# A change to a kernel

A Trainium2 kernel in raw Bass. Each change is traced through the code before it is run; then its result is given, and at the end why.

## The inputs

From the reference program:

~~~python
kernel_name = 'mk_adaln_d1_jaxref_r8_ad3f20'
_drawn_inputs = setup_inputs
def setup_inputs(seed: int=0):
    np.random.seed(seed)
    _w = jnp.asarray
    def _L0_attn_setup():
        import jax, jax.numpy as jnp
        import numpy as np
        NUM_HEADS = 16
        LN_EPS = 1e-05
        key = jax.random.key(seed)
        ks = jax.random.split(key, 5)
        B, S, E = (4, 128, 128)
        x = jax.random.normal(ks[0], (B, S, E), dtype=jnp.float32)
        Wq = jax.random.normal(ks[1], (E, E), dtype=jnp.float32) * E ** (-0.5)
        Wk = jax.random.normal(ks[2], (E, E), dtype=jnp.float32) * E ** (-0.5)
        Wv = jax.random.normal(ks[3], (E, E), dtype=jnp.float32) * E ** (-0.5)
        Wo = jax.random.normal(ks[4], (E, E), dtype=jnp.float32) * E ** (-0.5)
        gamma = jnp.ones((E,), dtype=jnp.float32)
        beta = jnp.zeros((E,), dtype=jnp.float32)
        return {'x': x, 'Wq': Wq, 'Wk': Wk, 'Wv': Wv, 'Wo': Wo, 'gamma': gamma, 'beta': beta}
    _L0_attn_in = _L0_attn_setup()
    def _L0_ffn_setup():
        import jax, jax.numpy as jnp
        import numpy as np
        E, K = (8, 2)
        key = jax.random.key(seed)
        ks = jax.random.split(key, 5)
        B, S, H, I = (2, 128, 128, 512)
        scale_h = 1.0 / np.sqrt(H)
        scale_i = 1.0 / np.sqrt(I)
        return {'hidden_states': jax.random.normal(ks[0], (B, S, H), jnp.float32), 'conf_w': jax.random.normal(ks[1], (E, H), jnp.float32) * 0.1 * scale_h, 'conf_b': jnp.zeros((E,), jnp.float32), 'gate_w': jax.random.normal(ks[2], (E, I, H), jnp.float32) * scale_h, 'up_w': jax.random.normal(ks[3], (E, I, H), jnp.float32) * scale_h, 'down_w': jax.random.normal(ks[4], (E, H, I), jnp.float32) * scale_i, 'wealth': jnp.ones((E,), jnp.float32)}
    _L0_ffn_in = _L0_ffn_setup()
    _L0_c = _w((lambda *s: np.random.randn(*s).astype(np.float32) * 0.05)(8, 128))
    _L0_wmod = _w((lambda *s: np.random.randn(*s).astype(np.float32) * 0.05)(128, 6 * 128) * 128 ** (-0.5))
    _d = {'L0_attn_x': _L0_attn_in['x'], 'L0_attn_Wq': _L0_attn_in['Wq'], 'L0_attn_Wk': _L0_attn_in['Wk'], 'L0_attn_Wv': _L0_attn_in['Wv'], 'L0_attn_Wo': _L0_attn_in['Wo'], 'L0_attn_gamma': _L0_attn_in['gamma'], 'L0_attn_beta': _L0_attn_in['beta'], 'L0_ffn_conf_w': _L0_ffn_in['conf_w'], 'L0_ffn_conf_b': _L0_ffn_in['conf_b'], 'L0_ffn_gate_w': _L0_ffn_in['gate_w'], 'L0_ffn_up_w': _L0_ffn_in['up_w'], 'L0_ffn_down_w': _L0_ffn_in['down_w'], 'L0_ffn_wealth': _L0_ffn_in['wealth'], 'L0_c': _L0_c, 'L0_wmod': _L0_wmod}
    _x0 = _d['L0_attn_x']
    _d['L0_attn_x'] = jax.random.normal(jax.random.fold_in(jax.random.key(seed), 1), (8, 512, 128), dtype=_x0.dtype)
    del _x0
    return _d
def setup_inputs(seed=0):
    import zlib
    import numpy as np
    out = dict(_drawn_inputs(seed))
    spreads = {'L0_attn_gamma': (1.0, 0.2),
     'L0_attn_beta': (0.0, 0.33),
     'L0_ffn_conf_b': (0.0, 0.1),
     'L0_ffn_wealth': (1.0, 0.2)}
    factors = {}
    for name, (base, spread) in spreads.items():
        noise = np.random.default_rng([zlib.crc32(name.encode()), seed]).standard_normal(out[name].shape)
        drawn = base * np.exp(spread * noise) if base else spread * noise
        out[name] = jnp.asarray(drawn.astype(out[name].dtype))
    for name, factor in factors.items():
        out[name] = (out[name] * factor).astype(out[name].dtype)
    return out
~~~

## The kernel

This version passes the check below. Parts that the changes do not touch are left out, as marked.

~~~python
from contextlib import ExitStack
import concourse.bass as bass
from concourse import mybir
ALU = mybir.AluOpType
ACT = mybir.ActivationFunctionType
AX = mybir.AxisListType
F32 = mybir.dt.float32
BF16 = mybir.dt.bfloat16
I32 = mybir.dt.int32
P = 128
B = 8
S = 512
E = 128
H = 16
D = E // H
TB = S // P
G = 4
J = H // G
NT = B * TB
PARTS = 3
MPARTS = 2
KROWS = D * PARTS * PARTS
KALL = MPARTS + KROWS
TRIO = 3
KMASK = KALL + -(-P // TRIO)
SPAN = 50
FAINT = -24
PAT = 64
STEPS = B * G
SOFTMAX_SCALE = float(D) ** -0.5
EPS = 1e-5
BIG = -1.0e30
NAT = 11
UNITS = 10
NBANKS, TBANKS = 4, 2
CHUNKS = (0, 1, 3, 2)
NX = 8
FF = 512
FC = FF // P
REGION = B * S + P
ROW = 132
TOK = B * S
FTILES = (2 * TOK) // P + NX - 1
PAIR = 2 * TB
YROWS = 2 * TOK + 2 * NX * P + TB
XROWS = NX * REGION + NX * P
U = 6
TURNS = -(-FTILES // U)
LAST = FTILES - U * (TURNS - 1)
LINKS = 27
HEAD = 5
FULL_B = 5
# ... lines 53 to 64 left out
def exp_blocks(u):
    if u < J:
        return [(0, u, 0)]
    if u < 2 * J:
        return [(0, u - J, 1), (384, u - J, 3)]
    return [(0, 2 * (u - 2 * J), 2), (256, 2 * (u - 2 * J) + 1, 2)]
def probs_block(sb):
    return {0: (0, 512, J), 1: (512 * J, 512, 2 * J), 3: (512 * J + 384, 512, 2 * J), 2: (1024 * J, 256, UNITS)}[sb]
def freed_by(unit, units, banks):
    return banks if unit >= banks else units - max(u for u in range(units) if u % banks == unit) + unit
def adaln_attention_moe(nc, x, cT, wmod, wqT, wkT, wvT, woT, gamma, beta,
                        confT, conf_b, wealth, gateT, upT, downT, out):
    qd = nc.dram_tensor("q_parts_dram", [B * E, PARTS, PARTS, S], BF16, kind="Internal").ap()
    kd = nc.dram_tensor("k_parts_dram", [B * E, PARTS, PARTS, S], BF16, kind="Internal").ap()
    xd = nc.dram_tensor("dispatched", [XROWS, ROW], F32, kind="Internal").ap()
    yd = nc.dram_tensor("expert_out", [YROWS, E], F32, kind="Internal").ap()
    with ExitStack() as ctx:
        def sb(name, shape, dt=F32):
            return ctx.enter_context(nc.sbuf_tensor(name, shape, dt))
        sems = {}
        def sem(name):
            sems[name] = ctx.enter_context(nc.semaphore(name))
            return sems[name]
        psN = ctx.enter_context(nc.psum_tensor("psN", [P, NBANKS, 512], F32))
        psT = ctx.enter_context(nc.psum_tensor("psT", [P, TBANKS, 512], F32))
        psO = ctx.enter_context(nc.psum_tensor("psO", [P, 512], F32))
        psM = ctx.enter_context(nc.psum_tensor("psM", [P, 512], F32))
# ... lines 92 to 274 left out
        def h_bank(b):
            return psT[:, 0] if isinstance(b, int) and b == B - 2 else psM
        def rows_of(b):
            return rows_last if isinstance(b, int) and b == B - 1 else rows
        yp = [probs[:, b // 4, b % 4 * 2 * TB * E:(b % 4 + 1) * 2 * TB * E].rearrange("p (k n e) -> p k n e", k=2, n=TB)
              for b in range(B)]
        def slots_of(b):
            return slots_last if isinstance(b, int) and b == B - 1 else slots
        passed = {e: sem(f"passed_{e}") for e in ("sp", "pe", "dve", "pool")}
        def hold(name, eng, s, value):
            eng.wait_ge(s, value)
            if not isinstance(value, int):
                eng.sem_inc(passed[name], 1)
        def step_at(b, g, n):
            return b + (g + n) // G, (g + n) % G
        def has_earlier(b):
            return not (isinstance(b, int) and b == 0)
        def there(b, g, n):
            return not isinstance(b, int) or 0 <= G * b + g + n < STEPS
        def has_batch(b):
            return not isinstance(b, int) or 0 <= b < B
        EARLY = 4
        LATER = {0: 4, 1: 5, 2: 6, 4: 7}
        def all_steps(step):
            for s in range(STEPS):
                step(s // G, s % G)
        def pairs_in(eng, first):
            for u in range(U):
                eng.wait_ge(y_out[u], 16 * (TURNS if u < LAST else TURNS - 1))
            for b in range(first, B, 2):
                eng.dma_start(yp[b].rearrange("p k n e -> p (k n e)"),
# ... lines 306 to 309 left out
        def _(sp):
            def x_load(b):
                sp.dma_start(xall[:, b], x[b].rearrange("(n p) e -> p n e", p=P)).then_inc(x_in[b], 16)
# ... lines 313 to 325 left out
            def parts_out(b, parts, ready, dst):
                hold("sp", sp, ready, b + 1)
                for i in range(PARTS):
                    sp.dma_start(dst(bass.ds(b * E, E), i), parts[:]).then_inc(qk_out, 16)
            def q_out(b):
                parts_out(b, qparts, q_parts, lambda rows, i: qd[rows, :, i, :])
            def k_out(b):
                parts_out(b, kparts, k_parts, lambda rows, i: kd[rows, i, :, :])
            def stacks_in(b, g):
                sp.dma_start(qst[g][0:MPARTS].rearrange("p j (n t) -> p (j n) t", t=P),
                             zero_b[0:MPARTS].unsqueeze(1).broadcast_to([MPARTS, J * TB, P])).then_inc(st_in[g], 16)
                for dst, src in ((qst[g], qd), (kst[g], kd)):
                    sp.dma_start(dst[MPARTS:KALL], src[bass.ds(b * E + g * J * D, J * D)]
                                 .rearrange("(j d) a b t -> (d a b) j t", j=J)).then_inc(st_in[g], 16)
            def max_rows(b, g):
                hold("sp", sp, m_row, 4 * b + g + 1)
                for a in range(MPARTS):
                    sp.dma_start(qst[g][a:a + 1].rearrange("p j (n t) -> p (j n) t", t=P),
                                 mrow[a * J * TB:(a + 1) * J * TB, :]).then_inc(m_in[g], 16)
            def step(b, g):
                if there(b, g, -1) and there(b, g, 3):
                    if g == 1:
                        hold("sp", sp, qk_out, 96 * (b + 2))
                    hold("sp", sp, t_full, UNITS * (4 * b + g))
                    stacks_in(*step_at(b, g, 3))
                if there(b, g, 1):
                    max_rows(*step_at(b, g, 1))
                if g == 0 and has_batch(b + 1):
# ... lines 354 to 409 left out
        @block.tensor
        def _(pe):
            bank = [None]
            def take(free=None):
                if bank[0] is not None:
                    pe.wait_ge(*bank[0])
                bank[0] = free
            def nat(b, g, k):
                if k == 0:
                    pe.wait_ge(st_in[g], 48 * (b + 1))
                ago = freed_by(k, NAT, NBANKS)
                if not (isinstance(b, int) and NAT * (4 * b + g) + k < ago):
                    pe.wait_ge(nat_done, NAT * (4 * b + g) + k + 1 - ago)
                for col, j, tb, w in nat_blocks(k):
                    if tb:
                        pe.matmul(psN[:, k % NBANKS, col:col + w - P], qst[g][0:KALL, j, tb * P:(tb + 1) * P],
                                  kst[g][0:KALL, j, 0:w - P], start=True, stop=True)
                    mm = pe.matmul(psN[:, k % NBANKS, col + w - P:col + w], qst[g][0:KMASK, j, tb * P:(tb + 1) * P],
                                   kst[g][0:KMASK, j, w - P:w], start=True, stop=True)
                mm.then_inc(nat_full, 1)
            def scores(b, g, u):
                if u == 0:
                    pe.wait_ge(m_in[g], 16 * MPARTS * (b + 1))
                ago = freed_by(u, UNITS, TBANKS)
                if not (isinstance(b, int) and UNITS * (4 * b + g) + u < ago):
                    pe.wait_ge(exp_done, UNITS * (4 * b + g) + u + 1 - ago)
                for col, j, blk in exp_blocks(u):
                    if blk < TB - 1:
                        pe.matmul(psT[:, u % TBANKS, col + P:col + S - P * blk], kst[g][0:KALL, j, blk * P:(blk + 1) * P],
                                  qst[g][0:KALL, j, (blk + 1) * P:S], start=True, stop=True)
                    mm = pe.matmul(psT[:, u % TBANKS, col:col + P], kst[g][0:KMASK, j, blk * P:(blk + 1) * P],
                                   qst[g][0:KMASK, j, blk * P:(blk + 1) * P], start=True, stop=True)
                mm.then_inc(t_full, 1)
            def values(b, g, c):
                if c == 0:
                    if g == 0:
                        pe.wait_ge(v_ready, b + 1)
                    if not (isinstance(b, int) and b == 0 and g == 0):
                        pe.wait_ge(oT_ready, 4 * b + g)
                blk = CHUNKS[c]
                base, stride, units = probs_block(blk)
                pe.wait_ge(exp_done, UNITS * (4 * b + g) + units)
                w = S - P * blk
                for j in range(J):
                    o = base + stride * j
                    mm = pe.matmul(psO[32 * j:32 * j + 32, blk * P:S], vaug[:, blk, g * J + j, :],
                                   probs[:, g % 2, o:o + w], start=(c == 0), stop=(c == TB - 1))
                mm.then_inc(pv_done, 1)
            def turn_values(b, g):
                take((og_done, 4 * b + g + 1))
                pe.wait_ge(oT_ready, 4 * b + g + 1)
                for n in range(TB):
                    mm = pe.transpose(psM[:, n * P:(n + 1) * P], oT[:, n * P:(n + 1) * P], identf[:])
                mm.then_inc(og_full, 1)
            def turn_max(b, g):
                take((m_row, 4 * b + g + 1))
                hold("pe", pe, m_parts, 4 * b + g + 1)
                pe.transpose(psM[:].bitcast(BF16)[0:MPARTS * J * TB, 0:P], mparts[:].rearrange("p a j n -> p (a j n)"),
                             identb[:]).then_inc(mT_full, 1)
            def turn_x(b):
                take((hT_ready, b + 1))
                pe.wait_ge(xn_ready, b + 1)
                for n in range(TB):
                    mm = pe.transpose(psM[:, n * P:(n + 1) * P], xn[:, n, :], identf[:])
                mm.then_inc(xT_full, 1)
            def project_q(b):
                take((q_r1, b + 1))
                pe.matmul(psM[:], wq[:], hT[:], start=True, stop=True).then_inc(q_full, 1)
            def project_k(b):
                take((k_r1, b + 1))
                pe.matmul(psM[:], wk[:], hT[:], start=True, stop=True).then_inc(k_full, 1)
            def project_v(b):
                take((v_tmp, b + 1))
                for n in range(TB):
                    mm = pe.matmul(psM[:, n * P:(n + 1) * P], hT[:, n * P:(n + 1) * P], wv[:], start=True, stop=True)
                mm.then_inc(v_full, 1)
            def turn_attn(b):
                take((lnT_ready, b + 1))
                pe.wait_ge(onn_ready, b + 1)
                for n in range(TB):
                    mm = pe.transpose(psM[:, n * P:(n + 1) * P], onn[:, n, :], identf[:])
                mm.then_inc(lnT_full, 1)
            def project_o(b):
                take((proj_ready, b + 1))
                for n in range(TB):
                    mm = pe.matmul(psM[:, n * P:(n + 1) * P], lnT[:, n * P:(n + 1) * P], wo[:], start=True, stop=True)
                mm.then_inc(wo_full, 1)
            def spread(b, bank):
                pe.matmul(bank, rowsel[:, b, :], mod8[:].rearrange("p i e -> p (i e)"),
                          start=True, stop=True).then_inc(bc_full, 1)
            def turn_h(b):
                if h_bank(b) is psM:
                    take((h2T_ready, b + 1))
                pe.wait_ge(h2_ready, b + 1)
                for n in range(TB):
                    mm = pe.transpose(h_bank(b)[:, n * P:(n + 1) * P], rows_of(b)[:, n, 0:E], identf[:])
                mm.then_inc(h2T_full, 1)
            def experts(b):
                if h_bank(b) is psM:
                    take((z_ready, b + 1))
                else:
                    pe.wait_ge(h2T_ready, b + 1)
                pe.matmul(h_bank(b)[:, 0:TB * NX], onesrow[:], confb[:].unsqueeze(1).broadcast_to([1, TB, NX]),
                          start=True, stop=False)
                for n in range(TB):
                    mm = pe.matmul(h_bank(b)[:, n * NX:(n + 1) * NX], h2T[:, n * P:(n + 1) * P], conf_w[:],
                                   start=False, stop=(n == TB - 1))
                mm.then_inc(z_full, 1)
            def rank(b):
                if h_bank(b) is psM:
                    take((r_chain, LINKS * b + 21))
                else:
                    pe.wait_ge(z_ready, b + 1)
                pe.wait_ge(taken_chain, 5 * b + 6)
                pe.matmul(h_bank(b)[:, 0:TB * NX], before_t[:], both[:].rearrange("p n e -> p (n e)"), start=True, stop=False)
                pe.matmul(h_bank(b)[:, 0:TB * NX], ones[:], taken[:, 0:TB].rearrange("p n e -> p (n e)"),
                          start=False, stop=True).then_inc(slot_full, 1)
            def count_head():
                take((head_counted, 1))
                pe.wait_ge(taken_chain, 5 * FULL_B + 1)
                pe.matmul(psM[:, 0:NX], ones[:], taken[:, TB], start=True, stop=True).then_inc(count_full, 1)
            def count_all():
                take()
                pe.wait_ge(taken_chain, 5 * B + 1)
                pe.matmul(psM[:, 0:NX], ones[:], taken[:, TB], start=True, stop=True).then_inc(count_full, 1)
            def step(b, g):
                for k in range(NAT):
                    if there(b, g, 2):
                        nat(*step_at(b, g, 2), k)
                    if k < UNITS:
                        scores(b, g, k)
                    if k == 1 and g == 2 and has_batch(b - 2):
                        rank(b - 2)
                    if k == 2 and g == 2 and has_batch(b - 1):
                        turn_attn(b - 1)
                    if k == (3 if g == 2 else 2) and there(b, g, -2):
                        turn_values(*step_at(b, g, -2))
                    if k == (5 if g == 2 else 4) and there(b, g, 1):
                        turn_max(*step_at(b, g, 1))
                    if k == 3 and there(b, g, -1):
                        values(*step_at(b, g, -1), 2)
                        values(*step_at(b, g, -1), 3)
                    if k == 10:
                        values(b, g, 0)
                        values(b, g, 1)
                    if isinstance(b, int) and k == 9 and 4 * b + g in LATER:
                        take((bc_ready, LATER[4 * b + g] + 1))
                        spread(LATER[4 * b + g], psM[:])
                    if g == 3 and has_batch(b + 2):
                        if k == 8:
                            turn_x(b + 2)
                        if k == 10:
                            project_q(b + 2)
                    if g == 0 and has_batch(b - 2):
                        if k == 8:
                            turn_h(b - 2)
                        if k == 10:
                            experts(b - 2)
                    if has_batch(b + 1):
                        if g == 0 and k == 5:
                            project_k(b + 1)
                        if g == 1 and k == 6:
                            project_v(b + 1)
                    if has_batch(b - 1):
                        if g == 2 and k == 7:
                            project_o(b - 1)
                    if (b, g, k) == (B - 1, 0, 6):
                        count_head()
            pe.wait_ge(wm_in, 16)
            pe.wait_ge(c_silu, 1)
            take((modT_ready, 1))
            for i in range(2):
                mm = pe.matmul(psM[:, i * B:(i + 1) * B], wm[:, i * E:(i + 1) * E], csil[:], start=True, stop=True)
            mm.then_inc(modT_full, 1)
            take((mod8_chain, 1))
            pe.matmul(psM[0:B, :], csil[:], wm[:, 2 * E:6 * E], start=True, stop=True).then_inc(mod8_full, 1)
            pe.wait_ge(ident_ready, 2)
            pe.wait_ge(w_in, 96)
            turn_x(0)
            pe.wait_ge(hT_ready, 1)
            project_q(0)
            project_k(0)
            project_v(0)
            pe.wait_ge(mod8_ready, 2)
            for b in range(EARLY):
                if b >= TBANKS:
                    pe.wait_ge(bc_ready, b - TBANKS + 1)
                spread(b, psT[:, b % TBANKS])
            pe.wait_ge(ones_in, 16)
            for k in range(NAT):
                nat(0, 0, k)
            turn_max(0, 0)
            for k in range(NAT):
                nat(0, 1, k)
            pe.wait_ge(bc_ready, EARLY)
            turn_x(1)
            project_q(1)
            pe.wait_ge(fc_in, 48)
            pe.wait_ge(f_const, 2)
            all_steps(step)
            L = B - 1
            turn_values(L, 2)
            for c in range(2, TB):
                values(L, 3, c)
            def between(j):
                if j == 0:
                    turn_values(L, 3)
                if j == 3:
                    turn_attn(L)
                    turn_h(L - 1)
                if j == 4:
                    project_o(L)
                if j == 5:
                    experts(L - 1)
                if j == 9:
                    turn_h(L)
                if j == 10:
                    rank(L - 1)
                    experts(L)
                if j == 15:
                    rank(L)
                if j == 17:
                    count_all()
            def turn_in(i, u):
                j, par = U * i + u, u % 2
                pe.wait_ge(xg_in[u], 16 * (i + 1))
                if not (isinstance(i, int) and j == 0):
                    pe.wait_ge(xgT_ready, j)
                pe.transpose(psX, xg[u][:, 0:E], identf[:]).then_inc(xgT_full, 1)
            def gate_up(i, u):
                j, par = U * i + u, u % 2
                pe.wait_ge(xgT_ready, j + 1)
                pe.wait_ge(ew_ready, j + 1)
                if not (isinstance(i, int) and j < 2):
                    pe.wait_ge(hh_ready, j - 1)
                for half, bank, full in ((0, psG, g_full), (1, psU, u_full)):
                    for c in range(FC):
                        mm = pe.matmul(bank[par][:, c * P:(c + 1) * P], ew[par][:, half, c * P:(c + 1) * P], xgT[par],
                                       start=True, stop=True)
                    mm.then_inc(full, 1)
            def down(i, u):
                j, par = U * i + u, u % 2
                e = pe.value_load(tile_w_i[0:1, bass.ds(j, 1)], min_val=0, max_val=NX - 1)
                pe.wait_ge(hh_ready, j + 1)
                if not (isinstance(i, int) and j == 0):
                    pe.wait_ge(y_ready, j)
                for c in range(FC):
                    mm = pe.matmul(psY, hh[par][:, c * P:(c + 1) * P], down_w[:, bass.ds(e, 1), c, :],
                                   start=(c == 0), stop=(c == FC - 1))
                mm.then_inc(y_full, 1)
            def at(i, u):
                return i + u // U, u % U
            def turn(i, last=False):
                for u in range(LAST if last else U):
                    if not (last and u == LAST - 1):
                        turn_in(*at(i, u + 1))
                    gate_up(i, u)
                    down(*at(i, u - 1))
            pe.wait_ge(tiles_ready, 1)
            pe.wait_ge(exp_done, UNITS * STEPS)
            turn_in(0, 0)
            for j in range(N1):
                turn_in(*divmod(j + 1, U))
                gate_up(*divmod(j, U))
                between(j)
                if j > 0:
                    down(*divmod(j - 1, U))
            pe.wait_ge(tiles_ready, 2)
            with pe.Fori(HEAD, TURNS - 1) as i:
                turn(i)
            turn(TURNS - 1, last=True)
            down(TURNS - 1, LAST - 1)
        @block.scalar
        def _(act):
            act.wait_ge(c_in, 16)
            nc.scalar.activation(cse[:], cs[:], ACT.Exp, scale=-1.0).then_inc(c_exp, 1)
            def q_pattern(g):
                nc.scalar.activation(qst[g][PAT:P].rearrange("p j (n t) -> p (j n) t", t=P),
                                     qpat[PAT:P].unsqueeze(1).broadcast_to([P - PAT, J * TB, P]), ACT.Copy
                                     ).then_inc(qpat_set, 1)
# ... lines 690 to 719 left out
            def shift_in(b):
                act.wait_ge(xT_full, b + 1)
                nc.scalar.activation(hT[:], psM[:], ACT.Identity, scale=modT[:, 1, bass.ds(b, 1)],
                                     bias=modT[:, 0, bass.ds(b, 1)]).then_inc(hT_ready, 1)
            def high(b, full, parts, done):
                act.wait_ge(full, b + 1)
                if not (isinstance(b, int) and b == 0):
                    act.wait_ge(qk_out, 96 * b)
                nc.scalar.activation(parts[:, 0, :], psM[:], ACT.Copy).then_inc(done, 1)
            def keep_v(b):
                act.wait_ge(v_full, b + 1)
                if not (isinstance(b, int) and b == 0):
                    act.wait_ge(v_ready, b)
                nc.scalar.activation(vtmp[:].rearrange("p n h d -> p (n h d)"), psM[:], ACT.Copy).then_inc(v_tmp, 1)
            def place_v(b):
                act.wait_ge(v_tmp, b + 1)
                if isinstance(b, int) and b == 0:
                    act.wait_ge(vaug_set, 2)
                else:
                    act.wait_ge(pv_done, 16 * b)
                nc.scalar.activation(vaug[:, :, :, 0:D], vtmp[:], ACT.Copy).then_inc(v_ready, 1)
            def keep_max(b, g):
                act.wait_ge(mT_full, 4 * b + g + 1)
                s = 4 * b + g
                if not (isinstance(b, int) and s == 0):
                    pb, pg = (b, g - 1) if g else (b - 1, G - 1)
                    act.wait_ge(m_in[pg], 16 * MPARTS * (pb + 1))
                nc.scalar.activation(mrow[:], psM[:].bitcast(BF16)[0:MPARTS * J * TB, 0:P], ACT.Copy).then_inc(m_row, 1)
            def exps(b, g, u):
                act.wait_ge(t_full, UNITS * (4 * b + g) + u + 1)
                if u == 0 and not (isinstance(b, int) and 4 * b + g < 2):
                    act.wait_ge(pv_done, 16 * b + 4 * g - 4)
                nc.scalar.activation(probs[:, g % 2, 512 * u:512 * (u + 1)], psT[:, u % TBANKS, :], ACT.Exp,
                                     scale=SOFTMAX_SCALE).then_inc(exp_done, 1)
            def keep_values(b, g):
                act.wait_ge(pv_done, 16 * b + 4 * g + 4)
                if not (isinstance(b, int) and 4 * b + g < 1):
                    act.wait_ge(og_full, 4 * b + g)
                nc.scalar.activation(oT[:], psO[:], ACT.Copy).then_inc(oT_ready, 1)
            def keep_attn(b):
                act.wait_ge(lnT_full, b + 1)
                nc.scalar.activation(lnT[:], psM[:], ACT.Identity, scale=gam[:, 0:1], bias=bet[:, 0:1]
                                     ).then_inc(lnT_ready, 1)
            def keep_spread(b, bank):
                act.wait_ge(bc_full, b + 1)
                nc.scalar.activation(modbc[:, b].rearrange("p i e -> p (i e)"), bank, ACT.Copy).then_inc(bc_ready, 1)
            def keep_h(b):
                act.wait_ge(h2T_full, b + 1)
                if has_earlier(b):
                    act.wait_ge(z_full, b)
                nc.scalar.activation(h2T[:], h_bank(b)[:], ACT.Copy).then_inc(h2T_ready, 1)
            def keep_z(b):
                act.wait_ge(z_full, b + 1)
                if has_earlier(b):
                    act.wait_ge(r_chain, LINKS * (b - 1) + 1 if isinstance(b, int) else LINKS * b)
                nc.scalar.activation(en[:].rearrange("p n e -> p (n e)"), h_bank(b)[:, 0:TB * NX], ACT.Exp, scale=-1.0
                                     ).then_inc(z_ready, 1)
            def exp_bids(b):
                act.wait_ge(r_chain, LINKS * b + 16)
                nc.scalar.activation(edbid[:], dbid[:], ACT.Exp).then_inc(ed_ready, 1)
            def step(b, g):
                for k in range(NAT):
# ... lines 782 to 787 left out
                    if isinstance(b, int) and k == 9 and 4 * b + g in LATER:
                        keep_spread(LATER[4 * b + g], psM[:])
                    if k == 4 and there(b, g, -1):
                        keep_values(*step_at(b, g, -1))
                    if g == 0 and k == 5 and has_earlier(b):
                        place_v(b)
                    if k == (5 if g == 2 else 4) and there(b, g, 1):
                        keep_max(*step_at(b, g, 1))
                    if g == 1 and k >= 7 and has_batch(b - 1):
# ... lines 797 to 836 left out
            L = B - 1
# ... lines 838 to 861 left out
            def silu(i, u):
                j, par = U * i + u, u % 2
                act.wait_ge(g_full, j + 1)
                if not (isinstance(i, int) and j < 2):
                    act.wait_ge(hh_ready, j - 1)
                nc.scalar.activation(sg[par], psG[par], ACT.Silu).then_inc(sg_ready, 1)
            def at(i, u):
                return i + u // U, u % U
            def turn(i, last=False):
                for u in range(LAST if last else U):
                    if not (last and u == LAST - 1):
                        keep_weights(*at(i, u + 1))
                    silu(i, u)
# ... lines 875 to 896 left out
        def _(dve):
            V = nc.vector
            def k_pattern(g):
                V.tensor_copy(kst[g][PAT:P].rearrange("p j (n t) -> p (j n) t", t=P),
                              kpat[PAT:P].unsqueeze(1).broadcast_to([P - PAT, J * TB, P])).then_inc(kpat_set, 1)
# ... lines 902 to 907 left out
            def stats(src, s6, chain, tiles):
                for n in tiles:
                    V.bn_stats(s6[:, n, :], src[:, n, :]).then_inc(chain, 1)
            def mean_var(s6, m2, chain, b, used):
                if used is not None and has_earlier(b):
                    hold("dve", dve, used, b)
                hold("dve", dve, chain, 8 * b + 4)
                for n in range(TB):
                    V.bn_aggr(m2[:, n, :], s6[:, n, :]).then_inc(chain, 1)
            def norm(src, m2, rs, dst, done, tiles):
                for n in tiles:
                    last = V.tensor_scalar(dst[:, n, :], src[:, n, :], m2(n), rs(n), ALU.subtract, ALU.mult)
                if TB - 1 in tiles:
                    last.then_inc(done, 1)
            def x_stats(b):
                dve.wait_ge(x_in[b], 16)
                if b > 0:
                    dve.wait_ge(st_chain, 8 * b)
                stats(xall[:, b], st, st_chain, range(TB))
                mean_var(st, mv[:, b], st_chain, b, None)
            def x_norm(b, tiles=range(TB)):
                if 0 in tiles and has_earlier(b):
                    hold("dve", dve, xT_full, b)
                norm(xall[:, b], lambda n: mv[:, bass.ds(b, 1), n, 0], lambda n: rstd[:, bass.ds(b, 1), n],
                     xn, xn_ready, tiles)
            def max_high(b, g):
                s = 4 * b + g
                hold("dve", dve, nat_done, NAT * (4 * b + g + 1))
                if not (isinstance(b, int) and s == 0):
                    hold("dve", dve, mT_full, s)
                nc.vector.tensor_reduce(mparts[:, 0], negm[:, g % 2].unsqueeze(3), axis=AX.X, op=ALU.max).then_inc(m_chain, 1)
            def max_low(b, g):
                hold("dve", dve, m_chain, 4 * b + g + 1)
                nc.vector.tensor_tensor(mparts[:, 1], negm[:, g % 2], mparts[:, 0], ALU.subtract).then_inc(m_parts, 1)
            def middle(b, res, parts, r1, mid):
                hold("dve", dve, r1, b + 1)
                nc.vector.tensor_copy(parts[:, 1, :], res[:]).then_inc(mid, 1)
            def residue(b, hi, parts, res, done, split):
                dve.wait_ge(hi, b + 1)
                if not (isinstance(b, int) and b == 0):
                    dve.wait_ge(split, b)
                nc.vector.tensor_tensor(res[:], psM[:], parts[:, 0, :], ALU.subtract).then_inc(done, 1)
            def maxima(b, g, k):
                dve.wait_ge(nat_full, NAT * (4 * b + g) + k + 1)
                if k == 0 and not (isinstance(b, int) and 4 * b + g < 2):
                    hold("dve", dve, m_parts, 4 * b + g - 1)
                blocks = nat_blocks(k)
                w = blocks[0][3]
                dst = negm[:, g % 2, blocks[0][1]:blocks[-1][1] + 1, blocks[0][2]]
                src = psN[:, k % NBANKS, 0:w * len(blocks)].rearrange("p (h s) -> p h s", s=w)
                nc.vector.tensor_reduce(dst, src, axis=AX.X, op=ALU.max, negate=True).then_inc(nat_done, 1)
            def normalise(b, g):
                dve.wait_ge(og_full, 4 * b + g + 1)
                v = psM[:].rearrange("p (n j c) -> p n j c", n=TB, j=J)
                nc.vector.reciprocal(rec[:], v[:, :, :, D]).then_inc(og_rec, 1)
                dve.wait_ge(og_rec, 4 * b + g + 1)
                if g == 0 and has_earlier(b):
                    hold("dve", dve, onn_ready, b)
                nc.vector.tensor_tensor(on[:, :, g * J * D:(g + 1) * J * D].rearrange("p n (j d) -> p n j d", j=J),
                                        v[:, :, :, 0:D], rec[:].unsqueeze(3).broadcast_to([P, TB, J, D]),
                                        ALU.mult).then_inc(og_done, 1)
            def gate_out(b):
                dve.wait_ge(wo_full, b + 1)
                if not (isinstance(b, int) and b == 0):
                    dve.wait_ge(x1_ready, b)
                nc.vector.tensor_tensor(proj[:], psM[:].rearrange("p (n e) -> p n e", n=TB),
                                        modbc[:, b, 0:1, :].broadcast_to([P, TB, E]), ALU.mult).then_inc(proj_ready, 1)
            def h_stats(b, tiles):
                hold("dve", dve, x1_ready, b + 1)
                stats(xall[:, b], st2, sr_chain, tiles)
            def over(ap, shape):
                return ap.unsqueeze(2).broadcast_to(shape)
            grid = [P, TB, NX]
            def route(b, i):
                def done(n):
                    hold("dve", dve, r_chain, LINKS * b + n)
                def last(ins):
                    ins.then_inc(r_chain, 1)
                slot = h_bank(b)[:, 0:TB * NX].rearrange("p (n e) -> p n e", n=TB)
                if i == 0:
                    hold("dve", dve, z_ready, b + 1)
                    last(V.tensor_scalar_add(t2[:], en[:], 1.0))
                if i == 1:
                    done(1)
                    last(V.reciprocal(t3[:], t2[:]))
                if i == 2:
                    done(2)
                    last(V.tensor_tensor(bids[:], t3[:], wealth_bc[:].unsqueeze(1).broadcast_to(grid), ALU.mult))
                for at, src, pick, best, rk in ((3, bids, first, best1, rank1), (9, masked_b, second, best2, rank2)):
                    if i == at:
                        done(at)
                        last(V.tensor_reduce(best[:], src[:], axis=AX.X, op=ALU.max))
                    if i == at + 1:
                        done(at + 1)
                        last(V.tensor_tensor(t2[:], src[:], over(best[:], grid), ALU.is_equal))
                    if i == at + 2:
                        done(at + 2)
                        last(V.tensor_tensor(t3[:], t2[:], pri[:].unsqueeze(1).broadcast_to(grid), ALU.mult))
                    if i == at + 3:
                        done(at + 3)
                        last(V.tensor_reduce(rk[:], t3[:], axis=AX.X, op=ALU.max))
                    if i == at + 4:
                        done(at + 4)
                        last(V.tensor_tensor(pick[:], t3[:], over(rk[:], grid), ALU.is_equal))
                if i == 8:
                    done(8)
                    last(V.scalar_tensor_tensor(out=masked_b[:], in0=first[:], scalar=BIG, in1=bids[:],
                                                op0=ALU.mult, op1=ALU.add))
                if i == 14:
                    done(14)
                    last(V.tensor_tensor(both[:], first[:], second[:], ALU.add))
                if i == 15:
                    done(15)
                    last(V.tensor_tensor(dbid[:], best2[:], best1[:], ALU.subtract))
                if i == 16:
                    hold("dve", dve, h2_ready, b + 1)
                    last(V.tensor_scalar(rows_of(b)[:, :, C_E0], rank1[:], -1.0, float(NX), ALU.mult, ALU.add))
                if i == 17:
                    last(V.tensor_copy(rows_of(b)[:, :, C_TOK], tok[:, bass.ds(TB * b, TB)]))
                if i == 18:
                    hold("dve", dve, ed_ready, b + 1)
                    last(V.tensor_scalar_add(wsum[:], edbid[:], 1.0))
                if i == 19:
                    hold("dve", dve, slot_full, b + 1)
                    last(V.tensor_tensor(t2[:], first[:], slot, ALU.mult))
                if i == 20:
                    last(V.tensor_tensor(t3[:], second[:], slot, ALU.mult))
                if i == 21:
                    done(19)
                    last(V.reciprocal(wfirst[:], wsum[:]))
                if i == 22:
                    done(20)
                    last(V.tensor_reduce(slotf[:, 0], t2[:], axis=AX.X, op=ALU.add))
                if i == 23:
                    done(21)
                    last(V.tensor_reduce(slotf[:, 1], t3[:], axis=AX.X, op=ALU.add))
                if i == 24:
                    done(22)
                    last(V.tensor_copy(rows_of(b)[:, :, C_W0], wfirst[:]))
                if i == 25:
                    last(V.tensor_tensor(rows_of(b)[:, :, C_W1], edbid[:], wfirst[:], ALU.mult))
                if i == 26:
                    done(24)
                    last(V.tensor_copy(slots_of(b)[:], slotf[:]))
            def step(b, g):
                for k in range(NAT):
                    if isinstance(b, int) and (b, k) == (0, 5) and g < 2:
                        x_stats(6 + g)
                    if has_batch(b - 2):
                        if g == 1 and k <= 8:
                            route(b - 2, 2 * k)
                        if g == 2 and k == 1:
                            route(b - 2, 18)
                        if g == 2 and k == 2:
                            route(b - 2, 21)
                        if g == 2 and k == 3:
                            route(b - 2, 24)
                            route(b - 2, 25)
                    if there(b, g, 2):
                        maxima(*step_at(b, g, 2), k)
                    if has_batch(b - 2):
                        if g == 1 and k <= 8:
                            route(b - 2, 2 * k + 1)
                        if g == 2 and k == 1:
                            route(b - 2, 19)
                            route(b - 2, 20)
                        if g == 2 and k == 2:
                            route(b - 2, 22)
                            route(b - 2, 23)
                        if g == 2 and k == 3:
                            route(b - 2, 26)
                    if k == 0 and there(b, g, 1):
                        max_high(*step_at(b, g, 1))
                    if k == 1 and there(b, g, 1):
                        max_low(*step_at(b, g, 1))
                    if k == (3 if g == 2 else 2) and there(b, g, -2):
                        normalise(*step_at(b, g, -2))
                    if g == 3 and has_batch(b - 1):
                        if k == 3:
                            h_stats(b - 1, (0, 1))
                        if k == 4:
                            h_stats(b - 1, (2, 3))
                        if k == 5:
                            mean_var(st2, mv2, sr_chain, b - 1, rsr_ready)
                    if g == 0 and has_batch(b + 1):
                        if k == 0 and has_earlier(b):
                            residue(b + 1, q_hi, qparts, qres, q_r1, q_parts)
                        if k == 2 and has_earlier(b):
                            middle(b + 1, qres, qparts, q_r1, q_mid)
                        if k == 6:
                            residue(b + 1, k_hi, kparts, kres, k_r1, k_parts)
                        if k == 7:
                            middle(b + 1, kres, kparts, k_r1, k_mid)
                    if has_batch(b - 1):
                        if g == 1:
                            if k == 2:
                                hold("dve", dve, og_done, 4 * b)
                                stats(on, stO, so_chain, (0, 1))
                            if k == 3:
                                stats(on, stO, so_chain, (2, 3))
                            if k == 4:
                                mean_var(stO, mvO, so_chain, b - 1, onn_ready)
                        if g == 2 and k == 8:
                            gate_out(b - 1)
                    if (b, g, k) == (B - 1, 0, 7):
                        dve.wait_ge(count_full, 1)
                        V.tensor_tensor(counts[:], psM[:, 0:NX], full_base[:], ALU.subtract).then_inc(head_counted, 1)
                    if (b, g, k) == (B - 1, 2, 4):
                        dve.wait_ge(head_counted, 1)
                        tiles_of(nfull)
                        running(nfull)
                    if (b, g, k) == (B - 1, 2, 6):
                        head_shares()
                    if (b, g, k) == (B - 1, 2, 9):
                        table(slice(0, N1), nfull, None)
                        V.nop().then_inc(tiles_ready, 1)
                    if (b, g, k) == (B - 1, 3, 6):
                        dve.wait_ge(t_full, UNITS * (STEPS - 1))
                        link(V.memset(padrows[:, :, 0:C_E0], 0.0))
                        link(V.memset(padrows[:, :, C_E0], -1.0))
                        link(V.memset(padrows[:, :, C_W0:], 0.0))
                        V.tensor_copy(padrows[:, :, C_TOK], padtok[:]).then_inc(dispatch_ready, 1)
            links = [0]
            def link(ins):
                ins.then_inc(f_chain, 1)
                links[0] += 1
                dve.wait_ge(f_chain, links[0])
            def tiles_of(n):
                link(V.tensor_tensor(over_thr, over(counts[:], [P, NX, NT]), thr[:].unsqueeze(1).broadcast_to([P, NX, NT]),
                                     ALU.is_gt))
                link(V.tensor_reduce(n[:], over_thr, axis=AX.X, op=ALU.add))
            def running(n):
                link(V.tensor_copy(cums[0][:, 4:], n[:, 0:NX]))
                a, c = cums
                for sh in (1, 2, 4):
                    link(V.tensor_tensor(c[:, 4:], a[:, 4:], a[:, 4 - sh:4 + NX - sh], ALU.add))
                    a, c = c, a
            def head_shares():
                own = nhead[:, 0:NX]
                link(V.tensor_tensor(own, nfull[:], cums[1][:, 4:], ALU.subtract))
                link(V.tensor_scalar(own, own, float(N1), 0.0, ALU.add, ALU.max))
                link(V.tensor_tensor(own, own, nfull[:], ALU.min))
            def table(js, n, first):
                w = js.stop - js.start
                wide = [P, w, NX]
                v = passed_by[:, 0:w * NX].rearrange("p (j e) -> p j e", e=NX)
                used, row = tile_used[:, 0:w], tile_row[:, 0:w]
                link(V.tensor_tensor(v, over(jv[:, 0:w], wide), cums[1][:, 4:].unsqueeze(1).broadcast_to(wide), ALU.is_ge))
                link(V.tensor_reduce(tile_e[:, js], v, axis=AX.X, op=ALU.add))
                link(V.tensor_tensor(v, v, n[:].unsqueeze(1).broadcast_to(wide), ALU.mult))
                link(V.tensor_reduce(used, v, axis=AX.X, op=ALU.add))
                if first is None:
                    link(V.tensor_tensor(used, jv[:, 0:w], used, ALU.subtract))
                else:
                    link(V.scalar_tensor_tensor(out=used, in0=jv[:, 0:w], scalar=first, in1=used, op0=ALU.add,
                                                op1=ALU.subtract))
                link(V.tensor_scalar(row, tile_e[:, js], float(REGION), None, ALU.mult))
                link(V.scalar_tensor_tensor(out=tile_row_i[:, js], in0=used, scalar=float(P), in1=row,
                                            op0=ALU.mult, op1=ALU.add))
                link(V.tensor_scalar(tile_w_i[:, js], tile_e[:, js], float(NX - 1), None, ALU.min))
            x_stats(0)
            dve.wait_ge(modT_full, 1)
            nc.vector.tensor_scalar_add(modT[:, 1, :], psM[:, B:2 * B], 1.0).then_inc(c_chain, 1)
            nc.vector.tensor_copy(modT[:, 0, :], psM[:, 0:B]).then_inc(modT_ready, 1)
            dve.wait_ge(mod8_full, 1)
            nc.vector.tensor_copy(mod8[:].rearrange("p i e -> p (i e)"), psM[0:B, :]).then_inc(mod8_chain, 1)
            dve.wait_ge(rs_ready, 1)
            x_norm(0)
            dve.wait_ge(pat_ready, 2)
            k_pattern(0)
            k_pattern(1)
            residue(0, q_hi, qparts, qres, q_r1, q_parts)
            middle(0, qres, qparts, q_r1, q_mid)
            residue(0, k_hi, kparts, kres, k_r1, k_parts)
            middle(0, kres, kparts, k_r1, k_mid)
            dve.wait_ge(mod8_chain, 1)
            for i in (0, 3):
                nc.vector.scalar_tensor_tensor(out=abs8[:, i, :], in0=mod8[:, i, :], scalar=-1.0, in1=mod8[:, i, :],
                                               op0=ALU.mult, op1=ALU.max).then_inc(mod8_chain, 1)
                nc.vector.tensor_scalar(sign8[:, i, :], mod8[:, i, :], 0.0, 2.0, ALU.is_ge, ALU.mult).then_inc(mod8_chain, 1)
            dve.wait_ge(mod8_chain, 5)
            for i in (0, 3):
                nc.vector.tensor_scalar_max(clamp8[:, i, :], abs8[:, i, :], 0.25).then_inc(mod8_chain, 1)
            dve.wait_ge(mod8_chain, 7)
            for i in (0, 3):
                nc.vector.scalar_tensor_tensor(out=mod8[:, i, :], in0=sign8[:, i, :], scalar=-1.0, in1=clamp8[:, i, :],
                                               op0=ALU.add, op1=ALU.mult).then_inc(mod8_chain, 1)
            nc.vector.tensor_scalar_add(mod8[:, 2, :], mod8[:, 2, :], 1.0).then_inc(mod8_chain, 1)
            dve.wait_ge(mod8_chain, 10)
            nc.vector.nop().then_inc(mod8_ready, 1)
            k_pattern(2)
            k_pattern(3)
            dve.wait_ge(f_const, 3)
            for dst, src in ((pri, pri_i), (base, base_i), (thr, thr_i), (jv, jv_i), (part, part_i), (tok, tok_i)):
                link(V.tensor_copy(dst[:], src[:]))
            link(V.tensor_scalar(part0[:], part[:], 0.0, None, ALU.is_equal))
            link(V.tensor_scalar(taken[:, TB], base[:], part0[:, 0:1], None, ALU.mult))
            V.nop().then_inc(taken_chain, 1)
            link(V.tensor_scalar_add(full_base[:], base[:], float(P) - 0.5))
            link(V.memset(cums[0][:, 0:4], 0.0))
            link(V.memset(cums[1][:, 0:4], 0.0))
            link(V.memset(nhead[:, NX:], 0.0))
            dve.wait_ge(fc_in, 48)
            for b in range(1, 4):
                x_stats(b)
            for k in range(NAT):
                maxima(0, 0, k)
            max_high(0, 0)
            max_low(0, 0)
            dve.wait_ge(rs_ready, 2)
            x_norm(1)
# ... lines 1219 to 1225 left out
            L = B - 1
# ... lines 1227 to 1272 left out
            def behind(j):
                if j == 0:
                    normalise(L, 3)
                    dve.wait_ge(og_done, 4 * B)
                    stats(on, stO, so_chain, range(TB))
                    mean_var(stO, mvO, so_chain, L, onn_ready)
            def keep_tile(i, u):
                j, par = U * i + u, u % 2
                dve.wait_ge(xgT_full, j + 1)
                if not (isinstance(i, int) and j < 2):
                    dve.wait_ge(u_full, j - 1)
                V.tensor_copy(xgT[par], psX).then_inc(xgT_ready, 1)
# ... lines 1285 to 1307 left out
            def weigh(i, u):
                j = U * i + u
                dve.wait_ge(y_full, j + 1)
                dve.wait_ge(dsc_chain, 5 * j + 5)
                V.tensor_scalar(ysb[u], psY, dsc[u][:, 3:4], None, ALU.mult).then_inc(y_ready, 1)
            def at(i, u):
                return i + u // U, u % U
            def turn(i, last=False):
                for u in range(LAST if last else U):
                    if not (last and u == LAST - 1):
                        keep_tile(*at(i, u + 1))
# ... lines 1319 to 1342 left out
        def _(pool):
# ... lines 1344 to 1355 left out
            def pattern(t, fills, done):
                off = KALL - PAT
                for i, fill in enumerate(fills):
                    gp.affine_select(out=t[PAT:P], in_=t[PAT:P], compare_op=ALU.not_equal, fill=fill, base=TRIO * off - i,
                                     pattern=[[1, P]], channel_multiplier=-TRIO).then_inc(pat_chain, 1)
                    pool.wait_ge(pat_chain, done + i + 1)
# ... lines 1362 to 1373 left out
            def inv_std(m2, ve, rs, chain, ready):
                gp.tensor_scalar(ve, m2, EPS, None, ALU.add).then_inc(chain[0], 1)
                hold("pool", pool, *chain)
                n = neghalf[:, 0] if len(ve.shape) == 2 else neghalf[:, 0:ve.shape[1]]
                gp.tensor_tensor(rs, ve, n, ALU.pow).then_inc(ready, 1)
            def x_inv(batches, n):
                pool.wait_ge(st_chain, 8 * batches.stop)
                inv_std(mv[:, batches, :, 1], vare[:, batches], rstd[:, batches], (rs_chain, n), rs_ready)
            def x_shift(batches):
                gp.tensor_scalar(shiftX[:, batches], mv[:, batches, :, 0], -1.0, None, ALU.mult).then_inc(sx_chain, 1)
                pool.wait_ge(rs_ready, 3)
                pool.wait_ge(sx_chain, 1)
                gp.tensor_tensor(shiftX[:, batches], shiftX[:, batches], rstd[:, batches], ALU.mult).then_inc(sx_ready, 1)
# ... lines 1387 to 1394 left out
            def o_inv(b):
                inv_shift(mvO, vareO, rstdO, shiftO, so_chain, onn_ready, rso_chain, rso_ready, b)
            def h_inv(b):
                inv_shift(mv2, vare2, rstd2, shift2, sr_chain, xr_ready, rsr_chain, rsr_ready, b)
            def low(b, res, parts, mid, done):
                hold("pool", pool, mid, b + 1)
                gp.tensor_tensor(parts[:, 2, :], res[:], parts[:, 1, :], ALU.subtract).then_inc(done, 1)
            def add_attn(b):
                hold("pool", pool, proj_ready, b + 1)
                gp.tensor_tensor(xall[:, b], xall[:, b], proj[:], ALU.add).then_inc(x1_ready, 1)
            def h_scale(b):
                hold("pool", pool, xr_ready, b + 1)
                gp.tensor_tensor(xn2[:], xn2[:], modbc[:, b, 2:3, :].broadcast_to([P, TB, E]), ALU.mult).then_inc(h2_chain, 1)
            def h_shift(b):
                hold("pool", pool, h2_chain, b + 1)
                if has_earlier(b) and rows_of(b) is rows:
                    hold("pool", pool, dispatched, 16 * 2 * TB * b)
                gp.tensor_tensor(rows_of(b)[:, :, 0:E], xn2[:], modbc[:, b, 1:2, :].broadcast_to([P, TB, E]), ALU.add).then_inc(h2_ready, 1)
# ... lines 1413 to 1423 left out
            def scatter(b, i):
                n, k = divmod(i, 2)
                hold("pool", pool, r_chain, LINKS * (b + 1))
                gp.indirect_dma_start(xd[:, :], bass.IndirectOffsetOnAxis(ap=slots_of(b)[:, k, n:n + 1], axis=0),
                                      rows_of(b)[:, n, :], None).then_inc(dispatched, 16)
            def scatter_step(b, g, c):
                if g in (2, 3) and has_batch(b - 2):
                    pool.wait_ge(exp_done, UNITS * (4 * b + g) + probs_block(CHUNKS[c])[2])
                    scatter(b - 2, TB * (g - 2) + c)
# ... lines 1433 to 1480 left out
            L = B - 1
# ... lines 1482 to 1498 left out
            def send(i, u):
                hold("pool", pool, y_ready, U * i + u + 1)
                gp.indirect_dma_start(yd[:, :], bass.IndirectOffsetOnAxis(ap=dest[u][:, 0:1], axis=0),
                                      ysb[u], None).then_inc(y_out[u], 16)
# ... lines 1503 to 1513 left out
def kernel(**inputs):
# ... lines 1515 to 1538 left out
    for name, v in arrays.items():
        v = np.ascontiguousarray(v)
        feed["in_" + name] = v
        args.append(nc.dram_tensor("in_" + name, v.shape, mb.dt.from_np(v.dtype), kind="ExternalInput").ap())
    out = nc.dram_tensor("out_0", (B, S, E), mb.dt.float32, kind="ExternalOutput").ap()
# ... lines 1544 to 1547 left out
~~~

## The check

Each version is built for the chip and then run in the instruction-level simulator with its race detector on. The run must end, and the outputs must be finite and agree with the reference within bounds. A version can fail by a data race, a semaphore race, a deadlock, NaN or inf, wrong values, a read of memory that it has not written, or a refusal by the build. The simulator fills memory that was never written with NaN and refuses most reads of bytes that still belong to an earlier tile.

## Change 1, to the kernel above

~~~diff
--- before.py
+++ after.py
@@ -542,7 +542,7 @@
                         rank(b - 2)
                     if k == 2 and g == 2 and has_batch(b - 1):
                         turn_attn(b - 1)
-                    if k == (3 if g == 2 else 2) and there(b, g, -2):
+                    if k == 3 and there(b, g, -2):
                         turn_values(*step_at(b, g, -2))
                     if k == (5 if g == 2 else 4) and there(b, g, 1):
                         turn_max(*step_at(b, g, 1))
@@ -1080,7 +1080,7 @@
                         max_high(*step_at(b, g, 1))
                     if k == 1 and there(b, g, 1):
                         max_low(*step_at(b, g, 1))
-                    if k == (3 if g == 2 else 2) and there(b, g, -2):
+                    if k == 3 and there(b, g, -2):
                         normalise(*step_at(b, g, -2))
                     if g == 3 and has_batch(b - 1):
                         if k == 3:
~~~

### Trace

1. The hunks, in order.
 - Hunk 1, PE `step`: for g in {0, 1, 3}, `turn_values(step s-2)` moves from k = 2 to k = 3; g = 2 was already at 3. It touches PSUM `psM`, SBUF `oT`, and semaphores `og_done` (through `take`), `oT_ready` and `og_full`.
 - Hunk 2, DVE `step`: for the same g, `normalise(step s-2)` moves from k = 2 to k = 3. It touches `psM`, `rec`, `on`, `og_full`, `og_rec`, `og_done` and, at g = 0 of the group, `onn_ready`.

2. Hunk 1, own waits. With s = 4b+g, `turn_values` waits `oT_ready` at (s-2)+1 = s-1. The PE already passed that value at step s-1, k = 10, where `values(b, g, 0)` runs `pe.wait_ge(oT_ready, 4 * b + g)` with 4b+g = s-1. For s = 5 both want 4. The wait adds nothing new.

3. Hunk 1, does ACT starve? `keep_values(s-1)` at ACT k = 4 waits `og_full` at s-1, which `turn_values(s-2)` supplies. It also waits `pv_done` 4s, supplied by `values(s-1, 3)`. At PE k = 3 the printed order is `turn_values`, then `values(…, 2)` and `values(…, 3)`, so both come in the same k, before the PE's k = 4 scores. Part of ACT's `step` is left out, so the exact place of its `exps` is not visible; nothing printed turns this into a cycle.

4. Hunk 1, `psM` order. `take((og_done, s-1))` waits for the former holder's release and registers its own. At g = 0 the next takers are `project_k` at k = 5 and the k = 4 `turn_max`; at g = 1 `turn_max` at k = 4 and `project_v` at k = 6; at g = 3 `turn_max` at k = 4. None sits between k = 2 and k = 3 for these g (`rank` and `turn_attn` are for g = 2), so the order of holders is unchanged. Each later holder waits for `og_done` s-1, so the bank is not overwritten before `normalise` has read it.

5. Hunk 2, g = 0 and g = 3. At g = 0, k = 2 holds `middle(b + 1, qres, …)`, which waits `q_r1`, incremented by the k = 0 `residue`; it does not depend on `normalise`. At g = 3, k = 3, `h_stats(b - 1, (0, 1))` waits `x1_ready` and comes after `normalise` in the code. Neither reads `on`.

6. Hunk 2, g = 1: does anything at k = 2 need the moved instruction? Here `step_at(b, 1, -2)` is (b-1, 3), the last group of batch b-1. In the same step, under `has_batch(b - 1)`, the DVE has `if k == 2: hold("dve", dve, og_done, 4 * b)` followed by `stats(on, stO, so_chain, (0, 1))`.
 - `og_done` is incremented only by `normalise`, once per call, at the end of `nc.vector.tensor_tensor(on[...]…)`.
 - Trips for b = 1: step s = 2 runs group 0 (`og_done` 1), s = 3 runs group 1 (2), s = 4 runs group 2 (3). At s = 0 and 1, `there(b, g, -2)` is false.
 - At s = 5, that is (1, 1), k = 2, the hold wants 4 while the count can be at most 3. The increment to 4 belongs to `normalise(0, 3)`, now at k = 3 of the same step, later on the same DVE stream.
 - Formerly at k = 2 the `normalise` line stood above the `stats` block, so the increment was issued before the wait.
 - A middle batch, b = 4: wait 16, at most 15 supplied. The last, b = 7: wait 28, at most 27.

7. Could another source close the gap? The other printed call is `normalise(L, 3)` in `behind`, for the final group after the steps. `hold` emits a plain `eng.wait_ge(s, value)`, which blocks the DVE sequencer; the Trainium skill describes each engine as having its own instruction stream and synchronising only through semaphores, so no later DVE instruction is fetched past it. The DVE `step` body is printed whole. The startup lines before it are partly left out, but an additional `normalise` there would need `og_full` from a `turn_values` that the printed PE startup does not contain.

8. Consequence. The DVE stops at (1, 1), k = 2. The PE then waits for `nat_done` from later `maxima` and for `og_done` 4 at its next `take`; ACT follows. The wait is unsatisfiable on every schedule.

9. Weighing. Hunk 1 alone stays consistent with the `psM` chain. Hunk 2 makes the DVE wait for its own later increment, which is certain and comes at the sixth step, before any output exists to be compared. No race was found ahead of that point. The forecast is a deadlock.

Verdict before the run: it deadlocks (chance of passing: 2 in 100).

### Result

The version deadlocked.

~~~text
DeadlockException: Deadlock detected!
simulate(): machine quiescent with 29 timeline(s) still parked — deadlock:
  core 0 I-12375: parked on SemWait { wait: SyncWait { sync_type: semaphore, id: 232, ant_name: Some("so_chain"), wait_mode: sem_ge_imm, wait_value: Some(8), wait_reg: None }, receive_overhead_ns: 35 }
  core 0 I-168: parked on SemWait { wait: SyncWait { sync_type: semaphore, id: 220, ant_name: Some("m_row"), wait_mode: sem_ge_imm, wait_value: Some(7), wait_reg: None }, receive_overhead_ns: 0 }
  core 0 I-1976: parked on SemWait { wait: SyncWait { sync_type: semaphore, id: 231, ant_name: Some("og_done"), wait_mode: sem_ge_imm, wait_value: Some(4), wait_reg: None }, receive_overhead_ns: 12 }
[cut]
~~~

## Trying a fix

Step 6 found it: the parked `og_done` wait of 4 is the value that the DVE's `hold` wants at (1, 1), k = 2. `so_chain` 8 and `m_row` 7 are downstream; the list is cut. The repair must put `hold` and `stats` behind the moved `normalise`, at k = 3.

~~~diff
--- before.py
+++ after.py
@@ -1101,5 +1101,5 @@
                     if has_batch(b - 1):
                         if g == 1:
-                            if k == 2:
+                            if k == 3:
                                 hold("dve", dve, og_done, 4 * b)
                                 stats(on, stO, so_chain, (0, 1))
~~~

At g = 1, k = 3 the DVE now issues `normalise` before the `hold`, so its increment to 4b can arrive. Both pairs of `stats` then run in order, and `mean_var` stays at k = 4 with unchanged `so_chain` counts. The order of `psM` holders is also unchanged. The remaining risk is an ordering in the left-out ACT or pool lines that the first deadlock hid; it looks small. Chance of passing: 92 in 100.

The patched version passed the check.

The run confirms that both hunks pass together once `hold` and `stats` follow `normalise`; it tests neither hunk alone, and the patched version was not run on a chip. The patch cures the fault. The `maxima` that stood between the two `stats` pairs now comes before both, and so, from b = 2, do the two `route` links of k = 3. The repair need not move `hold` and `stats`: returning the DVE `normalise` to k = 2 for g = 1 would also put it above the `hold` (not run). The message does not name the engine parked on `og_done`; the PE's k = 4 `turn_max` wants 4 too.

## Why change 1 failed

A wait cannot be met by an increment that its own instruction stream issues only later. Before the change, `normalise` stood above the `hold` at the same k, and that printed order let the wait in front of `stats` be met. The rule comes from the code. The Trainium skill's page on debugging hangs lists an unsatisfiable set of semaphore waits as a cause, so a chip would hang too (not run).

The trace in hindsight. The forecast was right. Step 6 decided it: the hold wants 4, at most 3 supplied; b = 4 (16 against 15) and b = 7 (28 against 27) recount correctly.

Step 8 is false in "The PE then waits for `nat_done` from later `maxima`". `maxima` for step 7 has run through k = 2, so `nat_done` is 80; `nat` at k = 4 needs 78, and 81 is first needed at k = 7. PE parks earlier, on `og_done` 4 in the k = 4 `turn_max`.

Step 4 is loose in "Each later holder waits for `og_done` s-1": `take` itself makes just the next taker wait for it; later ones follow in PE program order.

Step 1 lists `onn_ready`, but the moved calls are for groups 2, 3 and 1; only group 0, at g = 2 of the step, waits for it, and that call did not move.

Step 3 left ACT's `exps` placement open; the patched version keeps both hunks and ends, so no cycle lay there. Step 7 ruled out a hidden `normalise` in the DVE startup from the printed PE startup; the parked `og_done` wait agrees that no hidden call supplied it.

To carry over. When an instruction moves later within one engine's stream, find every wait on the semaphore it increments. On the same engine, count whether any wait now precedes the increment it needs, for each value of g separately. On another engine, ask whether the moved instruction, or anything now ahead of it in its stream, depends on work behind that wait.
